# A change to a kernel

A Trainium2 kernel in Tile. Each change is traced through the code before it is run; then its result is given, and at the end why.

## The inputs

From the reference program:

~~~python
kernel_name = 'mk_conv_preact_d4_conv_nchw128_6a3816'
~~~

The reference program's inputs, by name, type and shape:

~~~text
x: float32 [8, 128, 96, 96]
L0_conv_dw_w: float32 [128, 1, 3, 3]
L0_conv_dw_b: float32 [128]
L0_conv_gn_w: float32 [128]
L0_conv_gn_b: float32 [128]
L0_conv_om_w: float32 [216, 128]
L0_conv_om_b: float32 [216]
L1_conv_kernel: float32 [128, 128, 3, 3]
L2_conv_weight: float32 [128, 1, 3, 3]
L2_conv_alpha_x: float32 []
L2_conv_alpha_w: float32 []
L3_conv_kernel: float32 [128, 9, 1, 128]
L3_conv_bias: float32 [128]
~~~

## The kernel

This version passes the check below. Parts that the changes do not touch are left out, as marked.

~~~python
import bisect
import heapq
from contextlib import ExitStack
from types import SimpleNamespace
import concourse.bass as bass
import concourse.tile as tile
from concourse import mybir
from concourse._compat import with_exitstack
from concourse.bass import ds
F32 = mybir.dt.float32
I32 = mybir.dt.int32
AF = mybir.ActivationFunctionType
ALU = mybir.AluOpType
AX = mybir.AxisListType
PSUM = bass.MemoryType.PSUM
DRAM = bass.MemoryType.DRAM
P = 128
NG = 8
GC = P // NG
K2 = 9
GK = NG * K2
RS = 2
NR = 3
RB = 4
CB = 2
CR = RB * CB
TAPS1 = (((3, 4), 7),)
TAPS2 = (((2, 2), 12), ((2, 2), 11))
SIGN_AT, SG, MINUS, TAP, QTAP = -34, 1.55, 3.95, 0.93, 0.82
POOL_AT, MERGE_AT, ACC_AT, LAST_AT = -15, 20, 10, 10
PE_AT, PE_PACE = 10, 3.2
DVE_AT, DVE_PACE = -40, 0.8
L1_AT, L1_PACE = -4, 5.0
SUM_AT = 2
STATS_AT = 59
KEEP12 = 14.0
LAG12 = 4
LG = 4
GN_EPS = 1e-5
# ... lines 40 to 54 stand in the diff
    def __init__(self, pool):
        self.pool, self.tile, self.left = pool, None, 0
class Pool:
    def __init__(self, tiles, in_order):
        self.tiles, self.free, self.in_order = tiles, list(range(len(tiles))), in_order
        self.made, self.given = 0, 0
class Plan:
    HOP = 0.06
    LATE = ("DVE", "POOL")
    SWITCH, KEEP = 0.1, 0.0
    def __init__(self):
        self.pools, self.tasks = {}, []
    def pool(self, name, tiles, in_order=True):
        self.pools[name] = Pool(tiles, in_order)
    def buf(self, name):
        b = Buf(self.pools[name])
        b.number = b.pool.made
        b.pool.made += 1
        return b
    def task(self, engine, cost, fn, deps, prio, uses=(), lag=0.05, shape=None, gap=0.0, first=-1e9, move=0.0):
        t = SimpleNamespace(engine=engine, cost=cost, fn=fn, prio=prio, uses=list(uses), lag=lag, after=[], shape=shape, gap=gap, first=first, move=move)
        t.number, t.wait = len(self.tasks), len(deps)
        for d in deps:
            d.after.append(t)
        for b in t.uses:
            b.left += 1
        self.tasks.append(t)
        return t
    def takes(self, t):
        need = {}
        for b in t.uses:
            if b.tile is None:
                n = need[b.pool] = need.get(b.pool, 0) + 1
# ... lines 88 to 90 left out
    def order(self):
        ready, busy, shape, events, done = {}, {}, {}, [], []
# ... lines 93 to 104 left out
        while True:
            started = True
            while started:
                started = False
                for e, q in ready.items():
# ... lines 110 to 112 left out
                    for k, (prio, _, t) in enumerate(q):
                        if pick is not None and prio > q[pick][0] + self.KEEP:
                            break
                        same = t.shape is None or t.shape == shape.get(e)
# ... lines 117 to 124 left out
                    if t.shape is not None:
                        cost += self.SWITCH if t.shape != shape.get(e) else 0.0
                        shape[e] = t.shape
# ... lines 128 to 192 left out
):
    nc = tc.nc
    N, _, H, W = x.shape
    HW = H * W
    NCH = H // CR
    FB = RB * W
    FC = CR * W
    KT = k3.shape[1]
    PAD3 = KT // 2
    assert H % CR == 0 and FB <= 512
    NB, HC = 2, P // 2
    YB, BR = 16, H // 16
    NQ, QC = 4, P // 4
    def half(j):
        return slice(j * HC, (j + 1) * HC)
    def quarter(j):
        return slice(j * QC, (j + 1) * QC)
# ... lines 210 to 212 left out
    def put_off(to, ap):
        def load():
            with nc.allow_non_contiguous_dma(reason="a few values per partition"):
                nc.sync.dma_start(to, ap)
        late.append(load)
    def load_const(ap, shape, name):
        t = const.tile(shape, F32, name=name)
# ... lines 220 to 223 left out
    idr = const.tile([P, QC], F32, name="idr")
# ... lines 225 to 227 left out
    for r in range(NQ):
        soon.append(lambda r=r: nc.scalar.dma_start(idr[quarter(r), :], c_ident[:QC, :QC]))
        put_off(
            gm4[quarter(r), :].rearrange("c (b k) -> c b k", k=QC), c_gmean[:QC, :QC].unsqueeze(1).to_broadcast([QC, NQ, QC])
        )
    for j in range(NB):
        for b in range(2):
            soon.append(lambda j=j, b=b: nc.scalar.dma_start(
                gmq[quarter(2 * j + b), half(j)].rearrange("c (e k) -> c e k", k=QC),
                c_gmean[:QC, :QC].unsqueeze(1).to_broadcast([QC, 2, QC]),
            ))
    amean = load_const(c_amean, [P, P], "amean")
    w2s = load_const(w2, [P, K2], "w2s")
# ... lines 241 to 245 left out
    dww = load_const(dw_w, [P, K2], "dww")
# ... lines 247 to 254 left out
    def norm_coefs(pool, psum, stats, mean_of, sc, bi, weight=None, bias=None):
# ... lines 256 to 288 left out
    def bank_view(ap):
        return ap[:, :, :FB].rearrange("p b (r w) -> p b r w", w=W)
# ... lines 291 to 294 left out
    def diagonals(pool, weights, name):
        dg = pool.tile([P, K2, P], F32, name=name)
        for t in range(K2):
            nc.vector.tensor_scalar(dg[:, t, :], ident[:], weights[:, t : t + 1], None, ALU.mult)
        return dg
    def layer0_image(x_img, xn, x1, dwd, pool, psum):
# ... lines 301 to 314 left out
        for c in range(NCH):
            ps = psum.tile([P, CB, 512], F32, name="ps_dw", tag="pm")
            for b in range(CB):
                r = c * CR + b * RB
                for t in range(K2):
                    r0, c0 = RS - 1 + r + t // 3, RS - 1 + t % 3
                    nc.tensor.matmul(
                        ps[:, b, :FB],
# ... lines 323 to 325 left out
                        stop=(t == K2 - 1),
                    )
            cols = x1[:, c * FC : (c + 1) * FC]
            nc.scalar.activation(
                cols.rearrange("p (b f) -> p b f", f=FB), ps[:, :, :FB], AF.Identity, bias=dwb[:]
            )
            for b in range(CB):
                nc.vector.bn_stats(st1[:, c * CB + b, :], x1[:, c * FC + b * FB : c * FC + (b + 1) * FB])
# ... lines 334 to 341 left out
    HB = H // NB
    RP = 1
    XR, XW = HB + 2 * RP, W + 2 * RS
    NST = HB // RB
    NF, NQ = 4, 4
    GR = 3 * K2
    HM = NG * GR // 2
    NS = 2 * RS + 1
    flag = const.tile([1, 1], I32, name="flag")
    xmean = const.tile([P, N], F32, name="xmean")
    with ExitStack() as ph:
# ... lines 353 to 357 left out
        xnd = dram.tile([N, BR, YB + 1, P, XW], F32, name="xnd")
        tmp = wp.tile([P, 6, W], F32, name="tmp")
        flat_tmp = tmp[:].rearrange("p k w -> p (k w)")
        dwq, dwp = (
            flat_tmp[:, 4 * P + k * NB * K2 : 4 * P + (k + 1) * NB * K2].rearrange("p (j t) -> p j t", j=NB) for k in range(2)
        )
        dwbq = wp.tile([P, 2], F32, name="dwbq")
        for a in range(2):
            for e in range(2):
                soon.append(lambda a=a, e=e: nc.scalar.dma_start(
                    dwq[quarter(2 * a + e), :, :], dw_w.rearrange("(j h c) t -> h c j t", h=2, c=QC)[a]
                ))
                put_off(dwbq[quarter(2 * a + e), :], dw_b.rearrange("(j h c) o -> j c (h o)", h=2, c=QC)[a])
        gq = flat_tmp[:, 2 * P : 4 * P].rearrange("p (j c) -> p j c", j=NB)
        for a in range(2):
            for e in range(2):
                put_off(gq[quarter(2 * a + e), :, :], c_gmean.rearrange("(j h c) k -> h c j k", h=2, c=QC)[a])
        junk = wp.tile([P, NB, FB], F32, name="junk")
        zero = flat_tmp[:, : RS * XW]
        nc.gpsimd.memset(zero, 0.0)
        dwn = wp.tile([P, NB, 3, 2, QC], F32, name="dwn")
        dwo = wp.tile([P, NB, 3, QC], F32, name="dwo")
        xq = wp.tile([P, XR, NB, XW], F32, name="xq")
        nc.gpsimd.memset(xq[:, :RP, :, :], 0.0)
        nc.gpsimd.memset(xq[:, XR - RP :, :, :], 0.0)
        nc.gpsimd.memset(xq[:, RP : XR - RP, :, :RS], 0.0)
        nc.gpsimd.memset(xq[:, RP : XR - RP, :, RS + W :], 0.0)
        ysum = wp.tile([P, N, 3, BR], F32, name="ysum")
        yq = wp.tile([P, 3], F32, name="yq")
        beyond = wp.tile([P, 2 * N * BR], F32, name="beyond")
        nc.vector.memset(beyond[:], 0.0)
        omg = wp.tile([P, NG * GR], F32, name="omg")
        ombc = wp.tile([P, 2], F32, name="ombc")
        one = wp.tile([1, 1], F32, name="one")
        nc.vector.memset(one[:], 1.0)
        gp8 = wp.tile([P, NG], F32, name="gp8")
        gc8 = wp.tile([P, NB, NG], F32, name="gc8")
        maskf = wp.tile([P, NF], F32, name="maskf")
        Lx = wp.tile([P, NB, YB, NG], F32, name="Lx")
        LyT = wp.tile([P, P], F32, name="LyT")
        sdds = [wp.tile([P, NF, 32], F32, name=f"sdd{k}") for k in range(2)]
        rvs = wp.tile([P, NB, NF], F32, name="rvs")
        sdp = wp.tile([P, NF], F32, name="sdp")
        plan = Plan()
# ... lines 402 to 409 stand in the diff
            pool = pp if psum else wp
            tiles = [pool.tile(shape, F32, name=f"{'ps_' if psum else ''}{name}{k}") for k in range(n)]
            plan.pool(name, tiles, in_order=in_order)
            if name == "y":
                spare = tiles[0][:].rearrange("p q f -> p (q f)")[:, : 6 * W].rearrange("p (k w) -> p k w", w=W)
            if name == "wx":
                bias_in, bias_by_g = (tiles[1][0:1, 0, j].rearrange("p s w -> p (s w)")[:, : 3 * GK] for j in range(2))
                put_off(bias_in, om_b.rearrange("k r -> (k r)").unsqueeze(0))
        def load_rows(i, lo, hi, on=nc.sync, hs=range(2)):
            for h in hs:
                for p in range(2):
                    for j in range(NB):
                        on.dma_start(
                            xq[quarter(2 * h + p), RP + lo : RP + hi, j, RS : RS + W],
                            x[i, j * HC + h * QC : j * HC + (h + 1) * QC, 2 * lo + p : 2 * hi : 2, :],
                        )
        free_rows, first_om = {}, []
        smalls = []
        for i in range(2):
            smalls.append({
                name: wp.tile([P, n], F32, name=f"{name}{i}")
                for name, n in (
                    ("st", NB * NST * 6), ("mv", 2 * NB), ("mean", NB), ("d", NB), ("sd", NB), ("sc", NB), ("bi", NB),
                    ("st1", 3 * NST), ("mv1", 2), ("d1", 8), ("mean1", 1), ("v1", 1), ("sd1", 1), ("scp", 1), ("bip", 1),
                )
            })
        maps = []
        def make_maps(at):
            v = nc.vector
            by_g = lambda t: t.rearrange("p (g c) -> p g c", g=NG)
            def masks():
                v.tensor_reduce(gp8[:], by_g(gmean[:]), AX.X, ALU.add)
                v.tensor_reduce(gc8[:], gq.rearrange("p j (g c) -> p j g c", g=NG), AX.X, ALU.add)
                v.tensor_reduce(
# ... lines 444 to 456 left out
            def places():
                for f in range(NF):
                    v.tensor_scalar(
                        gq[:, 0, f * 32 : (f + 1) * 32].rearrange("p (y g) -> p y g", g=NG),
                        gp8[:].unsqueeze(1).to_broadcast([P, NQ, NG]), maskf[:, f : f + 1], None, ALU.mult,
# ... lines 462 to 466 left out
            t = plan.task(
                "PE", 0.4, lambda: nc.tensor.transpose(b1.tile[:, 0, :P], gq[:, 0, :], ident[:]), [t], at, uses=[b1], lag=0.2,
# ... lines 469 to 476 left out
            t = plan.task("PE", 0.4, bias_rows, [first], at, uses=[b], lag=0.2)
            maps.append(plan.task("DVE", 0.2, lambda: v.tensor_copy(ombc[:HM, :], b.tile[:HM, 0, 0:2]), [t], at, uses=[b]))
        def paced(behind):
            def task(engine, cost, fn, deps, prio, **more):
                return plan.task(engine, cost, fn, deps, prio + behind, **more)
            return task
        def image(i, at, before=()):
# ... lines 484 to 487 left out
            for m in range(0, NST, step):
                rows = (m * RB, (m + step) * RB)
                deps = [t for k in range(m - 1, m + step + 1) for t in free_rows.get((i - 1, k), [])] + list(before)
                when = at + LOAD_AT + 3 * m
                if i:
                    deps += first_om if i == 1 and m >= GATE else []
                    loads += [[task("SP", 5.0, lambda r=rows: load_rows(i, *r), deps, when, lag=0.6, move=3.4)]] * step
# ... lines 495 to 511 left out
            def start_off():
                nc.scalar.activation(off[:, 0], sums[:, 0, :, 0], AF.Identity, scale=-1.0 / (2 * FB))
            prev = []
            for m in range(NST // 2 if on_act else 0):
                for k in range(2):
                    for j in range(NB):
                        t = task(
                            "ACT", 1.12, lambda k=k, m=m, j=j: total_of(k, m, j), loads[2 * m] + prev,
                            at + LOAD_AT + 8 + 6 * m + STATS_LATE,
                        )
                        stats.append(t)
                    if m == k == 0:
                        prev = [task("ACT", 0.25, start_off, stats, at + LOAD_AT + 8 + STATS_LATE)]
            for m in range(0 if on_act else NST):
                for j in range(NB):
                    stats.append(task(
# ... lines 528 to 531 left out
                        loads[m], at + LOAD_AT + 8 + 3 * m,
# ... lines 533 to 535 left out
            def aggr():
                if on_act:
                    n = 1.0 / (NST * FB)
# ... lines 539 to 563 left out
            t = plan.task(
                "PE", 0.7, lambda: means(b1.tile), [t, *ready], -1e6, uses=[b1], lag=0.1,
# ... lines 566 to 568 left out
            t = plan.task(
                "PE", 0.4, lambda: nc.tensor.matmul(b2.tile[:, 0, 0:NB], gmq[:], d[:], start=True, stop=True),
# ... lines 571 to 591 left out
            when = at + NORM_AT + 40
            t = plan.task("ACT", 0.5, spread, [coefs, *maps, *placed[-1:]] + residuals.get(i - 2, []), when)
            b5 = plan.buf("w")
            t = plan.task("PE", 0.5, lambda: to_places(b5.tile), [t], when, uses=[b5], lag=0.2)
            placed.append(plan.task("ACT", 1.2, lambda: diagonal(b5.tile), [t], when, uses=[b5]))
# ... lines 597 to 601 left out
            for k, a in enumerate(todo):
                norms.append(task(
                    "ACT", 0.7, lambda a=a: norm(*a), [coefs], at + NORM_AT + 1.5 * k
# ... lines 605 to 613 left out
            for e in range(BR):
                t = task("SP", 4.0, lambda e=e: copy_rows(e), norms, at + (COPY_AT if i else COPY_LATE) + 5 * e, lag=2.2, move=3.9, **({} if i else {"first": COPY_FROM + 4 * e}))
                copied.setdefault(i, []).append(t)
            for k in range(NST):
                free_rows[i, k] = list(copied[i])
            st1 = small["st1"][:].rearrange("p (k c) -> p k c", k=3)
            outs, stats1 = [], []
            for c in range(NST):
                ps = plan.buf("s" if i == 0 and c % 2 else "w")
                need = (norms[: NB * (c + 2)] if c < NST - 1 else norms) + (ready if i == 0 else [])
                prev = []
                def near(t, ps=ps, c=c):
                    r0, c0 = RP + c * RB, RS - 1 + t
                    for j in range(NB):
                        for h in range(2):
                            nc.tensor.matmul(
                                ps.tile[half(j), h, :FB],
                                dwn[half(h), j, t].rearrange("p e c -> p (e c)"),
                                xq[half(h), r0 : r0 + RB, j, c0 : c0 + W],
                                start=(t == 0),
                                stop=False,
                            )
                def over(t, ps=ps, c=c):
                    c0 = RS - 1 + t
                    for j in range(NB):
                        for p in range(2):
                            r0 = RP + c * RB + 1 - 2 * p
                            for h in range(2):
                                of = quarter(2 * h + p)
                                nc.tensor.matmul(
                                    ps.tile[quarter(2 * j + 1 - p), h, :FB],
                                    dwo[of, j, t],
                                    xq[of, r0 : r0 + RB, j, c0 : c0 + W],
                                    start=False,
# ... lines 648 to 658 stand in the diff
                        free_rows[i, k] = free_rows[i, k] + prev
                x1 = plan.buf("x1")
                def evict(c=c, x1=x1, ps=ps):
                    for h in range(2):
                        nc.scalar.activation(
                            x1.tile[:, h, :], ps.tile[:, h, :FB], AF.Identity, accum_out=st1[:, h, c : c + 1]
                        )
                ev = plan.task("ACT", 1.5, evict, prev, when + 16 - AHEAD, uses=[ps, x1])
                stats1.append(plan.task(
                    "ACT", 0.97,
                    lambda c=c, x1=x1: nc.scalar.activation(
                        junk[:], x1.tile[:], AF.Square, accum_out=st1[:, 2, c : c + 1]
                    ),
                    [ev], when + 18, uses=[x1],
                ))
                def store(c=c, x1=x1):
                    for j in range(NB):
                        for p in range(2):
                            nc.sync.dma_start(
                                x1d[i, j, p].rearrange("(h c) k w -> c h (k w)", h=2)[:, :, c * FB : (c + 1) * FB],
                                x1.tile[quarter(2 * j + p), :, :],
                            )
                outs.append(plan.task("SP", 2.4, store, [ev], when + 18, uses=[x1], lag=2.2, move=1.3))
            mv1, mean1, v1, sd1, scp, bip = (small[k] for k in ("mv1", "mean1", "v1", "sd1", "scp", "bip"))
            d1, mb, sq = (small["d1"][:, a:b] for a, b in ((0, 3), (3, 5), (5, 8)))
            n1 = NST * FB
            def aggr1():
                nc.vector.tensor_reduce(d1, st1, AX.X, ALU.add)
                nc.vector.scalar_tensor_tensor(mb, d1[:, 0:2], 1.0 / n1, dwbq[:], ALU.mult, ALU.add)
            def spread1():
                nc.scalar.activation(sq[:, 0:2], d1[:, 0:2], AF.Square, scale=1.0 / n1, accum_out=sq[:, 2:3])
                nc.scalar.activation(mv1[:, 0:1], d1[:, 2:3], AF.Identity, scale=1.0 / n1)
                nc.scalar.activation(mv1[:, 1:2], sq[:, 2:3], AF.Identity, bias=mv1[:, 0:1], scale=-1.0)
            def sum1(ps):
# ... lines 693 to 706 left out
            when = -1e6
            g = plan.task("DVE", 0.3, aggr1, [*stats1, *constants], when)
            t = plan.task("ACT", 0.7, spread1, [g], when, lag=0.1)
            b3 = plan.buf("w")
            u = plan.task("PE", 0.5, lambda: sum1(b3.tile), [g, *constants], when, uses=[b3])
            t = plan.task("DVE", 0.5, lambda: mid1(b3.tile), [t, u], when, uses=[b3])
            b4 = plan.buf("w")
            t = plan.task(
                "PE", 0.4, lambda: nc.tensor.matmul(b4.tile[:, 0, 0:1], amean[:], v1[:], start=True, stop=True),
                [t], when, uses=[b4],
            )
            t = plan.task(
                "ACT", 1.6, lambda: nc.scalar.activation(sd1[:], b4.tile[:, 0, 0:1], AF.Sqrt, bias=eps[:], scale=0.5),
                [t], when, uses=[b4],
            )
            t = plan.task("DVE", 0.8, lambda: end1(b4.tile), [t], when, uses=[b4])
            slots = {}
            for j in range(BR + 2 * RS):
                slots[j] = plan.buf("xs")
                first = max(j - 2 * RS, 0)
                need = copied[i] + zeros[i]
                when = CH * (i * BR + first) + SHIFT * (j - first) - SLOT_AT
                slots[j].load = task(
# ... lines 730 to 734 left out
                    need, when, uses=[slots[j]], lag=0.6, move=2.4,
                )
            return outs, t, scp, bip, slots
        def chunk(i, dy, made):
            outs, coefs1, scp, bip, slots = made
            n = i * BR + dy
            at = CH * n
# ... lines 742 to 751 left out
            om = plan.buf("om")
            kept = []
            for m in range(2):
                oe = plan.buf("oe")
                evs = []
                for h in range(2):
                    ps = plan.buf("w")
                    def project(ps=ps, m=m, h=h):
                        rows = x1.tile[:].rearrange("p y w -> p (y w)")
                        for b in range(CB):
                            f0 = (h * CB + b) * FB
                            nc.tensor.matmul(
                                ps.tile[:HM, b, :FB], omg[:, m * HM : (m + 1) * HM], rows[:, f0 : f0 + FB], start=True, stop=True
                            )
                    when = at + X1_AT + 9 + OM_STEP * (2 * m + h)
                    t = task("PE", 1.35, project, [ge, *maps], when, uses=[ps, x1], lag=0.5, shape=P)
                    evs.append(plan.task(
                        "ACT", 0.95,
                        lambda ps=ps, oe=oe, m=m, h=h: nc.scalar.activation(
                            oe.tile[:HM].rearrange("p y w -> p (y w)")[:, h * FC : (h + 1) * FC].rearrange("p (b f) -> p b f", b=CB),
                            ps.tile[:HM, :, :FB], AF.Identity, bias=ombc[:HM, m : m + 1],
                        ),
                        [t], when + 2 - AHEAD, uses=[ps, oe],
# ... lines 775 to 780 left out
            moved = [plan.task(
                "SP", 0.6,
                lambda: nc.sync.dma_start(
                    om.tile[:].rearrange("p a k w -> p (a k w)"),
                    omd[n].rearrange("y (g k) w -> (y g) (k w)", g=NG),
                ),
                kept, at + X1_AT + 25, uses=[om], lag=0.6, move=4.6,
            )]
            if n == 0:
                first_om[:] = moved
                for j in range(SLOTS_FROM, BR + 2 * RS):
                    moved[0].after.append(slots[j].load)
                    slots[j].load.wait += 1
            wx = plan.buf("wx")
            cols = lambda ap: ap.rearrange("p k w -> p (k w)")
            tent = {}
            for a, name in ((1, "ty"), (0, "tx")):
                t0, tm, tp = (plan.buf(name) for _ in range(3))
                tent[a] = {0: t0, -1: tm, 1: tp}
                offs = lambda a=a: om.tile[:, a]
                fns = (
                    (lambda o=offs, t=t0: nc.scalar.activation(t.tile[:], o(), AF.Abs), [t0, om]),
# ... lines 803 to 809 left out
                    (lambda o=offs, t=tm: nc.scalar.activation(t.tile[:], o(), AF.Relu, scale=-1.0), [tm, om]),
                    (lambda o=offs, t=tp: nc.scalar.activation(t.tile[:], o(), AF.Relu), [tp, om]),
                )
                prev = []
                for k, (fn, uses) in enumerate(fns):
                    prev = [plan.task("ACT", 1.2 if k == 1 else 0.98, fn, moved + prev, at + X1_AT + 33 + 6 * (1 - a) + k, uses=uses)]
                    tent[a, k] = prev[0]
# ... lines 817 to 821 left out
            def build(where, size, fn, uses, deps=()):
                on, engine, per, over, scratch = where
                steps[0] += 1
                return [plan.task(
                    engine, over + per * size, lambda: fn(on, scratch), list(deps), at + X1_AT + 36 + steps[0], uses=uses, lag=0.1,
                )]
            on_pool = (nc.gpsimd, "POOL", 2.14e-3 * W, 0.19, tmp[:])
            on_dve = (nc.vector, "DVE", 1.1e-3 * W, 0.1, spare)
            def shift(where, d, t):
                ty, v = tent[1][d], d + 1
                t = build(
                    where, K2, lambda on, s: on.tensor_tensor(ty.tile[:], ty.tile[:], om.tile[:, 2], ALU.mult), [ty, om],
                    [tent[1, step[d]], *t],
                )
                tx = tent[0][0]
                t = build(
                    where, K2,
                    lambda on, s: on.tensor_tensor(
                        flat(wx.tile[:, v, :, 1 : NS - 1]), flat(grid(tx)), flat(grid(ty)), ALU.mult
                    ),
                    [tx, ty, wx], [tent[0, 2], *t],
                )
                for e, end_k, end_s, ks, ss in ((-1, 0, 0, 1, 1), (1, 2, NS - 1, 0, 2)):
                    te = tent[0][e]
                    t = build(
                        where, 3,
                        lambda on, s, te=te, end_k=end_k, end_s=end_s: on.tensor_tensor(
                            wx.tile[:, v, :, end_s], grid(te)[:, :, end_k], grid(ty)[:, :, end_k], ALU.mult
                        ),
                        [te, ty, wx], [tent[0, step[e]], *t],
                    )
                    def inner(on, scratch, te=te, ks=ks, ss=ss):
                        part = scratch.rearrange("p (y x) w -> p y (x w)", y=3)
                        on.tensor_tensor(part, flat(grid(te)[:, :, ks : ks + 2]), flat(grid(ty)[:, :, ks : ks + 2]), ALU.mult)
                        to = flat(wx.tile[:, v, :, ss : ss + 2])
                        on.tensor_tensor(to, to, part, ALU.add)
                    t = build(where, 12, inner, [te, ty, wx], t)
                return t
            def fold(where, to, of, first, deps):
                def add(on, scratch):
                    rows = lambda d, a: wx.tile[:, d, a : a + 2].rearrange("p y x w -> p (y x w)")
                    on.tensor_tensor(rows(1, to), rows(1, to), rows(first, of), ALU.add)
                return build(where, 2 * NS, add, [wx], deps)
# ... lines 865 to 870 left out
            known = (up, upper, lower, lower, lower)
            total = plan.buf("s")
            adds = []
            def add_all(weights, of, first, last):
                for r in range(NQ):
                    for f in range(NF):
                        rows32 = slice(32 * r, 32 * r + 32)
                        nc.tensor.matmul(
                            total.tile[32 * f : 32 * f + 32, r, :FB], weights(rows32, f), of(rows32, f), start=first, stop=last
# ... lines 880 to 882 left out
            adds.append(plan.task(
                "PE", 0.83,
# ... lines 885 to 889 left out
                [mid.load, placed[i]], at, uses=[total, mid], lag=0.5, shape=32,
# ... lines 891 to 894 left out
            for sy in range(NS):
                wb = plan.buf("wb")
                d, y = places[sy]
                cp = plan.task(
                    "ACT", 0.62,
                    lambda wb=wb, d=d, y=y: nc.scalar.activation(
                        wb.tile[:, : NS * W], wx.tile[:, d, y].rearrange("p x w -> p (x w)"), AF.Identity
                    ),
                    known[sy], at + SHIFT * (sy - 1) - AHEAD, uses=[wb, wx], lag=0.1,
                )
                slot = slots[dy + sy]
                last_chunk = n == N * BR - 1
                on_pool_k = LAST_ON_POOL if last_chunk else EACH_ON_POOL if n >= FROM_CHUNK else ()
                sx = 0
                while sx < NS:
                    shared = k in on_pool_k
                    m = PAIR if not shared and sx + PAIR <= NS and not any(k + e in on_pool_k for e in range(PAIR)) else 1
                    pr = plan.buf(("oe" if last_chunk else "oe") if shared else "pr")
                    when = at + SHIFT * sy + SHIFT / NS * sx
                    def mul(wb=wb, pr=pr, slot=slot, sx=sx, m=m):
                        rows = slot.tile[:, :, sx : sx + W]
                        parts, *free = rows.ap
                        nc.vector.tensor_tensor(
                            pr.tile[:, :m],
                            wb.tile[:, sx * W : (sx + m) * W].rearrange("p (s w) -> p s w", s=m).unsqueeze(2).to_broadcast([P, m, GC, W]),
                            bass.AP(rows.tensor, rows.offset, [parts, [1, m], *free]),
                            ALU.mult,
                        ) if m > 1 else nc.vector.tensor_tensor(
                            pr.tile[:, 0],
                            wb.tile[:, sx * W : (sx + 1) * W].unsqueeze(1).to_broadcast([P, GC, W]),
                            rows,
                            ALU.mult,
                        )
                    def mul_pool(pr=pr, slot=slot, sx=sx, d=d, y=y):
                        nc.gpsimd.tensor_tensor(
                            pr.tile[:],
                            wx.tile[:, d, y, sx].unsqueeze(1).to_broadcast([P, GC, W]),
                            slot.tile[:, :, sx : sx + W],
# ... lines 933 to 939 stand in the diff
                        k += 1
                        adds.append(plan.task(
                            "PE", 0.82,
                            lambda pr=pr, last=(k == NS * NS), e=e, shared=shared: add_all(
                                lambda rows32, f: idr[rows32, :],
                                lambda rows32, f: (pr.tile if shared else pr.tile[:, e])[rows32, 4 * f : 4 * f + 4, :],
                                False, last,
                            ),
                            [t, adds[-1]], when + SHIFT / NS * e + 2, uses=[pr, total], lag=0.5, shape=32,
                        ))
                    sx += m
            y = plan.buf("y")
            ev = plan.task(
                "ACT", 1.5,
                lambda: nc.scalar.activation(
                    y.tile[:], total.tile[:, :, :FB], AF.Identity, accum_out=ysum[:, i, 0, dy : dy + 1]
                ),
                [adds[-1]], at + CH - AHEAD, uses=[total, y],
            )
            for h in range(2):
                squares.setdefault(i, []).append(plan.task(
                    "ACT", 0.95,
                    lambda h=h: nc.scalar.activation(
                        junk[:], y.tile[:, 2 * h : 2 * h + 2, :], AF.Square, accum_out=ysum[:, i, 1 + h, dy : dy + 1]
                    ),
                    [ev], at + CH + 6, uses=[y],
                ))
            for f in range(NF):
                def store(f=f):
                    to = y1[i, dy].rearrange("y p w -> (y p) w").rearrange("(r l f c) w -> f l r (c w)", r=NQ, l=32, f=NF)
                    nc.sync.dma_start(to[f], y.tile[32 * f : 32 * f + 32])
                plan.task("SP", 0.6, store, [ev], at + CH + 3, uses=[y], lag=2.2, move=0.65)
            return lower
        neg1 = wp.tile([P, 1], F32, name="neg1")
        nc.vector.memset(neg1[:], -1.0)
        def y_stats(i, at):
# ... lines 976 to 986 left out
            t = plan.task(
                "PE", 0.4, lambda: nc.tensor.matmul(b.tile[:, 0, 0:2], LyT[:], yq[:, 0:2], start=True, stop=True), [t], at,
# ... lines 989 to 1004 left out
        ready = [plan.task("ACT", 0.55 * len(soon), lambda: [load() for load in soon], [], -1e6, lag=3.0)]
        ready = [plan.task("DVE", 3.6, prepare, ready, -1e6)]
        constants = [plan.task("SP", 0.6, load, [], CH * -BR - 29, lag=3.0) for load in late]
        zeros = {}
        for i in range(N):
            zeros[i] = [
                plan.task(
                    "SP", 0.6,
                    lambda i=i, d=d, y=y: nc.sync.dma_start(
                        xnd[i, d : d + RS, y].rearrange("d c w -> c d w"), zero.rearrange("p (d w) -> p d w", w=XW)
                    ),
                    [], CH * (i - 1) * BR - 28, lag=2.2, move=0.45,
# ... lines 1017 to 1019 left out
        make_maps(CH * -BR + 20)
        made = {0: image(0, -CH * BR)}
        for i in range(N):
            for dy in range(BR):
                loaded = chunk(i, dy, made[i])
                if dy == 0 and i + 1 < N:
                    made[i + 1] = image(i + 1, CH * BR * i, [] if i or not HOLD else loaded)
            y_stats(i, CH * BR * (i + 1) + 20)
# ... lines 1028 to 1034 left out
        t = plan.task("PE", 0.4, lambda: nc.tensor.transpose(pt.tile[:1, 0, :P], m1[:], ident[:]), [t], -1e6, uses=[pt], lag=0.1)
# ... lines 1036 to 1039 left out
    with tc.If(far > 0), ExitStack() as ph:
# ... lines 1041 to 1043 left out
        pg = ph.enter_context(tc.tile_pool(name="pg", bufs=2, space=PSUM))
        TH, TW = H + 3, W + 3
        Q = 4 * GC
# ... lines 1047 to 1068 left out
        with tc.For_i(0, N) as i:
# ... lines 1070 to 1084 left out
            with tc.For_i(0, BR) as d:
                nc.vector.tensor_copy(ycur[:], yfirst[:])
                nc.vector.tensor_scalar(yfirst[:], yfirst[:], 1.0, None, ALU.add)
                with tc.For_i(0, YB) as y:
                    xr = gs.tile([P, W], F32, name="xr")
                    nc.sync.dma_start(xr[:], x1d[:].rearrange("(y d) c w -> y d c w", d=BR)[ds(y, 1), ds(d, 1)].rearrange("o p c w -> (o p c) w"))
                    om = pg.tile([P, CB, 512], F32, name="om", tag="pm")
                    nc.tensor.matmul(om[:W, 0, : 3 * GK], xr[:], omw[:], start=True, stop=True)
                    loc = gs.tile([W, 3, GK], F32, name="loc")
                    nc.vector.tensor_tensor(
                        loc[:], om[:W, 0, : 3 * GK].rearrange("p (j k) -> p j k", j=3), ombr[:], ALU.add
# ... lines 1096 to 1120 left out
                    for q in range(4):
                        wy = (fr if q // 2 else fo)[:, 1, :]
                        wx = (fr if q % 2 else fo)[:, 0, :]
                        nc.vector.tensor_tensor(wq[:, :, q], wy, wx, ALU.mult)
# ... lines 1125 to 1134 left out
                    nc.vector.tensor_tensor(
                        gv,
                        gv,
                        wq[:].rearrange("p k q -> p (k q)").unsqueeze(2).to_broadcast([W, GK * 4, GC]),
# ... lines 1139 to 1155 left out
        for i in range(N):
            st = gs.tile([P, NCH * CB, 6], F32, name="st")
            for c in range(NCH):
# ... lines 1159 to 1163 left out
                for b in range(CB):
                    nc.vector.bn_stats(st[:, c * CB + b, :], yr[:, b * FB : (b + 1) * FB])
# ... lines 1166 to 1177 left out
    with ExitStack() as ph:
        wx = ph.enter_context(tc.tile_pool(name="wx", bufs=1))
# ... lines 1180 to 1182 left out
        plan = Plan()
        plan.KEEP = KEEP12
        NP1 = CR // 2
        NP2 = NCH // 2
        PR, NS = 2 * CR, 2
        plan.pool("pq", [pp.tile([P, NQ, 512], F32, name="pq_C")])
        plan.pool("pd", [pp.tile([P, CB, 512], F32, name="pd_C")])
        plan.pool("v", [pv.tile([P, 2, 256], F32, name=f"pv_C{k}") for k in range(2)], in_order=False)
        for name, n, shape in (
            ("yw", 3, [P, CR + 2, W + 2]), ("d", 2, [P, 4, NP1, W + 2]),
            ("sg", 1, [P, PR + 2, W]), ("th", 1, [P, PR + 2, W]), ("xq", 2, [P, PR + 2, W + 2]),
            ("ac", 2, [P, CB, FB]), ("q", 2, [P, FB]), ("o", 2, [P, NQ, FB]), ("pt", 8, [P, CB, FB]),
        ):
            pool = wx if name in ("yw", "d", "sg", "th") else wp
            tiles = [pool.tile(shape, F32, name=f"{name}C{k}") for k in range(n)]
# ... lines 1198 to 1208 left out
        wsg = wp.tile([P, K2], F32, name="wsg")
        wth = wp.tile([P, K2], F32, name="wth")
        dgs = [wp.tile([P, K2, QC], F32, name=name) for name in ("dgv", "dgx")]
        def tap_weights(at, before):
# ... lines 1213 to 1221 left out
            def quarter_mean():
                nc.vector.tensor_scalar(gm4[:], gm4[:], 1.0 / NQ, None, ALU.mult)
            plan.task("DVE", 0.3, quarter_mean, before, at)
            s = plan.task("DVE", 0.4, both, [s], at)
            return [s] + [
                plan.task("DVE", 0.16, lambda a=(dg, w, t): diagonal(*a), [s], at)
                for dg, w in zip(dgs, (wsg, w2s)) for t in range(K2)
# ... lines 1229 to 1263 left out
        def centre(i, coefs, deps, prio):
# ... lines 1265 to 1270 left out
            centres[i] = [
                plan.task(
                    "POOL", 0.45, lambda k=k, op=op: nc.gpsimd.tensor_tensor(to[:, k - 1, :], km1[:, k, 1, :], sdi[:], op),
# ... lines 1274 to 1277 left out
        smalls = [
            {
                name: wp.tile([P, n], F32, name=f"{name}C{i}")
                for name, n in (
                    ("st2", NCH * CB * 6), ("st3", NQ * NP2 * 6), ("wc", 1),
                    *((f"{a}_{b}", 1) for a in ("mean", "v", "sd", "sc", "bi") for b in "yv"), ("mv_v", 2),
                    ("mv_o", 2 * NQ), ("d_o", NQ), ("mean_o", 1), ("sd_o", 1),
# ... lines 1285 to 1288 left out
        CENTER = K2 // 2
        all_taps = [(0, t) for t in range(K2) if t != CENTER] + [(1, t) for t in range(K2)]
# ... lines 1291 to 1295 left out
        def edge(tile_, c, last):
            if c == 0:
                nc.gpsimd.memset(tile_[:, 0, :], 0.0)
            if c == last:
                n = tile_.shape[1]
                nc.gpsimd.memset(tile_[:, n - 1, :], 0.0)
        uncentred = {}
        def group_coefs(i, kind, mv, deps, prio):
# ... lines 1304 to 1309 left out
            t = plan.task(
                "PE", 0.4, lambda: nc.tensor.matmul(b1.tile[:, 0, 0:1], gmean[:], mv[:, 0:1], start=True, stop=True),
# ... lines 1312 to 1316 left out
            t = plan.task(
                "PE", 0.4, lambda: nc.tensor.matmul(b2.tile[:, 0, 0:1], gmean[:], v[:], start=True, stop=True),
# ... lines 1319 to 1332 left out
        def y_coefs(i, prio, before=()):
            return group_coefs(i, "y", ymv[:, i, :], list(before), prio)
        def conv_chunk(i, c, coefs, at, before):
# ... lines 1336 to 1340 left out
            def load():
# ... lines 1342 to 1349 left out
            t = plan.task("SP", 1.3, load, [], at - 60, uses=[yw], lag=3.0)
            if c in (0, NCH - 1):
                t = plan.task("POOL", 0.2, lambda: edge(yw.tile[:], c, NCH - 1), [t], at - 20, uses=[yw])
# ... lines 1353 to 1359 left out
            for k, a, b, op in ((1, 1, 2, ALU.add), (0, 0, 2, ALU.subtract), (3, 1, 3, ALU.subtract), (2, 2, 1, ALU.subtract)):
                made[k] = plan.task(
                    "POOL", 0.92,
# ... lines 1363 to 1370 left out
            flat = lambda ps: ps.tile[:].rearrange("p a b -> p (a b)")[:, :FB]
# ... lines 1372 to 1377 left out
            for m, k in enumerate((1, 0, 3, 2)):
                ms[k] = plan.buf("v")
                last = [plan.task(
                    "PE", 2.05, lambda ps=ms[k], k=k: products(ps, k), [made[k], weights1[-1], *centres[i]] + last,
                    at + L1_PACE * m, uses=[ms[k], d], lag=0.4,
                    shape=P,
# ... lines 1384 to 1430 left out
        def tap_pair(i, p, norms, at, n_pools, n_pe):
# ... lines 1432 to 1437 left out
            near = norms[max(2 * p - 1, 0) : 2 * p + 3]
            later = at + 20
            readers = [
                plan.task("ACT", SG, lambda: nc.scalar.activation(sg.tile[:, :n, :], v, AF.Sign), near, at + SIGN_AT, uses=[sg]),
                plan.task(
                    "ACT", SG + 0.05, lambda: nc.scalar.activation(th.tile[:, :n, :], v, AF.Tanh, scale=alx[:]), near,
# ... lines 1444 to 1446 left out
            t = plan.task(
                "POOL", MINUS,
# ... lines 1449 to 1456 left out
            signs = plan.task("POOL", MINUS, plus, [t], at + SIGN_AT + 5, uses=[sg, th, xq])
# ... lines 1458 to 1462 left out
            def tap_pe(src, t, first):
                for j in range(NQ):
                    for b in range(NQ):
                        t_, rows, cols = rows_from(src, t, b * RB, RB)
                        nc.tensor.matmul(
                            pq.tile[quarter(b), j, :FB], dgs[src][quarter(j), t, :], t_[quarter(j), rows, cols],
                            start=first, stop=False,
                        )
            def merge(parts, last):
                for j in range(NQ):
                    for b in range(NQ):
                        nc.tensor.matmul(
                            pq.tile[quarter(b), j, :FB], idr[quarter(j), :], parts[b // CB].tile[quarter(j), b % CB, :],
# ... lines 1476 to 1486 left out
            def on_pool(h, at, taps):
                parts, sums = [], []
                for k, (_, t) in enumerate(taps):
                    pt = plan.buf("pt")
                    done = plan.task(
# ... lines 1492 to 1495 left out
                        near, at + POOL_AT + k, uses=[pt],
                    )
                    readers.append(done)
                    if k:
                        done = plan.task(
                            "POOL", 1.8,
# ... lines 1502 to 1507 left out
            def on_dve(h, at, taps):
                pd = plan.buf("pd")
                last = plan.task(
                    "ACT", 0.8,
                    lambda: nc.scalar.activation(bank_view(pd.tile), rows8(0, CENTER, h), AF.Identity, scale=s["wc"][:]),
                    near, at + DVE_AT - 2, uses=[pd], lag=0.1,
                )
                readers.append(last)
                for k, (src, t) in enumerate(taps):
                    last = plan.task(
                        "DVE", TAP, lambda src=src, t=t: tap_dve(src, t, h, pd),
                        near + ([signs] if src else []) + [last], at + DVE_AT + DVE_PACE * k, uses=[pd] + ([xq] if src else []),
# ... lines 1520 to 1524 left out
                t = plan.task(
                    "ACT", 0.8,
                    lambda: nc.scalar.activation(ac.tile[:], pd.tile[:, :, :FB], AF.Identity, bias=s["mean_v"][:]),
# ... lines 1528 to 1536 left out
            prev = []
            for k, (src, t) in enumerate(pe_taps):
                prev = [plan.task(
                    "PE", QTAP, lambda src=src, t=t, k=k: tap_pe(src, t, k == 0),
                    near + ([signs] if src else []) + prev, at + PE_AT + PE_PACE * k, uses=[pq] + ([xq] if src else []), lag=0.3,
                    shape=QC,
                )]
                if not src:
                    readers += prev
                if k == 0:
                    first = prev
            added = plan.task(
                "PE", QTAP, lambda: merge([a for a, _ in sums], False), first + [t for _, ts in sums for t in ts],
                at + MERGE_AT, uses=[pq] + [a for a, _ in sums], lag=0.3, shape=QC,
            )
            t = plan.task(
                "PE", QTAP, lambda: merge([a for a, _ in dves], True), [t for _, t in dves] + prev + [added], later + LAST_AT,
                uses=[pq] + [a for a, _ in dves], lag=0.3, shape=QC,
            )
            o = plan.buf("o")
            t = plan.task(
                "ACT", 1.5, lambda: nc.scalar.activation(o.tile[:], pq.tile[:, :, :FB], AF.Identity), [t], later + LAST_AT,
                uses=[pq, o],
            )
            def store():
                for b in range(NQ):
                    f0 = (p * NQ + b) * FB
                    nc.sync.dma_start(
                        x3[i].rearrange("(j c) f -> c j f", c=QC)[:, :, f0 : f0 + FB], o.tile[quarter(b), :, :]
                    )
            plan.task("SP", 2.4, store, [t], later + LAST_AT, uses=[o], lag=2.5)
            st = s["st3"][:].rearrange("p (j c k) -> p j c k", j=NQ, k=6)
            stats = [
# ... lines 1570 to 1572 left out
                for j in range(NQ)
            ]
            return readers + [dves[0][1], dves[1][1]], stats
        def out_coefs(i, stats, at):
            s = smalls[i % 2]
            mv, d, mean, sd = s["mv_o"][:].rearrange("p (j k) -> p j k", k=2), s["d_o"], s["mean_o"], s["sd_o"]
            st = s["st3"][:].rearrange("p (j f) -> p j f", j=NQ)
            def aggr():
                for j in range(NQ):
# ... lines 1582 to 1584 left out
            def means(ps):
                nc.tensor.matmul(ps[:, 0, 0:NQ], gm4[:], mv[:, :, 0], start=True, stop=True)
                for j in range(NQ):
                    nc.tensor.matmul(ps[quarter(j), 1, 0:1], gm4[:, quarter(0)], mv[:, j, 0:1], start=True, stop=True)
            def mid(ps):
                nc.vector.tensor_copy(mean[:], ps[:, 1, 0:1])
                for j in range(NQ):
                    add_square(d[:, j : j + 1], ps, j, mv[:, j, 0:1], mv[:, j, 1:2])
            def variances(ps):
                for j in range(NQ):
# ... lines 1595 to 1602 left out
            t = plan.task("PE", 0.7, lambda: means(b1.tile), [t], at, uses=[b1])
            t = plan.task("DVE", 0.7, lambda: mid(b1.tile), [t], at, uses=[b1])
            b2 = plan.buf("v")
            t = plan.task("PE", 0.5, lambda: variances(b2.tile), [t], at, uses=[b2])
# ... lines 1607 to 1649 left out
    with ExitStack() as ph:
        wx = ph.enter_context(tc.tile_pool(name="wxD", bufs=1))
        size = [P, N, LG, W]
        xts, xgs = [wx.tile(size, F32, name="xtD0")], [wx.tile(size, F32, name="xgD0")]
# ... lines 1654 to 1658 left out
        for h, (a, b) in enumerate(halves):
            rows_in.append(wx.tile([P, b - a, WR], F32, name=f"row{h}"))
            nc.vector.memset(rows_in[h][:], 0.0)
            trs.append([wx.tile([P, 2, b - a, VR], F32, name=f"tr{k}_{h}") for k in range(3)])
# ... lines 1663 to 1671 left out
        def pair(h):
            pa, pb, m2 = state[h]
            nf = m2.shape[1]
# ... lines 1675 to 1698 left out
        def load(g, queue=nc.sync):
# ... lines 1700 to 1712 left out
        with tc.manual_schedule():
            load(0, nc.gpsimd)
            load(1)
            for i in range(N):
                norm(0, i)
            for n, (g, r, h) in enumerate(order + [(None, 0, h) for h in range(len(halves))]):
# ... lines 1719 to 1760 left out
                if k == 0 and g > 0 and g + 1 < H // LG:
                    load(g + 1)
# ... lines 1763 to 1770 left out
):
    import numpy as np
    def by_kind(a):
        a = np.asarray(a)[: NG * K2 * 3].reshape(NG, K2 * 3, -1)
        kinds = (a[:, 0 : 2 * K2 : 2], a[:, 1 : 2 * K2 : 2], a[:, 2 * K2 :])
        return np.stack([k.reshape(GK, -1) for k in kinds])
    _, _, H, W = x.shape
    f = np.float32
    gk = np.arange(GK)
    px, py = (gk % 3 - 1).astype(f), (gk % K2 // 3 - 1).astype(f)
    res = np.arange(NR)
    sx, sy = (p[:, None] + (res - p[:, None] + 1) % NR - 1 for p in (px, py))
    ch = np.arange(P)
    sel = np.zeros((P, len(shift_places()), P), f)
    for n, (y, x_) in enumerate(shift_places()):
        reach = (abs(py - y) <= 1) & (abs(px - x_) <= 1)
        sel[:GK, n] = (gk[:, None] // K2 == ch[None, :] // GC) & reach[:, None]
    first = (gk // K2) * (H + 3) * (W + 3) + 2 * (W + 3) + 2
    return {
        "x": x,
        "dw_w": np.asarray(L0_conv_dw_w).reshape(P, K2),
# ... lines 1792 to 1796 left out
        "k1": np.asarray(L1_conv_kernel).transpose(1, 2, 3, 0).reshape(P, K2, P),
        "w2": np.asarray(L2_conv_weight).reshape(P, K2),
# ... lines 1799 to 1806 left out
        "c_shift": np.concatenate([px[:, None] - sx, py[:, None] - sy], 1).astype(f),
# ... lines 1808 to 1810 left out
def kernel(**inputs):
# ... lines 1812 to 1816 left out
    for name, a in _arrays(**inputs).items():
        a = np.ascontiguousarray(a)
        arrays[f"in_{name}"] = a
        args.append(nc.dram_tensor(f"in_{name}", a.shape, mybir.dt.from_np(a.dtype), kind="ExternalInput").ap())
    args.append(nc.dram_tensor("out_0", inputs["x"].shape, F32, kind="ExternalOutput").ap())
# ... lines 1822 to 1825 left out
~~~

## The check

Each version is built for the chip and then run in the instruction-level simulator with its race detector on. The run must end, and the outputs must be finite and agree with the reference within bounds. A version can fail by a data race, a semaphore race, a deadlock, NaN or inf, wrong values, a read of memory that it has not written, or a refusal by the build. The simulator fills memory that was never written with NaN and refuses most reads of bytes that still belong to an earlier tile. Tile gives a tile its slot at its first write; tiles of one tag take their slots in the order in which the code first writes them, while other ready work may be reordered; a deadlock over slots is found when the kernel is built.

## Change 1, to the kernel above

~~~diff
--- before.py
+++ after.py
@@ -40,15 +40,15 @@
 def shift_places():
     every = [(sy, sx) for sy in range(-RS, RS + 1) for sx in range(-RS, RS + 1)]
     return sorted(every, key=lambda s: (s[0] % NR, s[1] % NR))
-CONV_COST = 0.66, 0.8
-CH, SHIFT, PE_KEEP = 47.0, 8.6, 2.0
-LOAD_AT, NORM_AT, COPY_AT, COPY_LATE, COPY_FROM = -140, -90, -20, 220, 52
-CONV_AT, CONV_STEP, CONV_PACE = -60, 20, 1.5
+CONV_COST = 1.98, 0.65
+CH, SHIFT, PE_KEEP = 47.0, 9.2, 2.0
+LOAD_AT, NORM_AT, COPY_AT, COPY_LATE, COPY_FROM = -200, -90, -50, 220, 52
+CONV_AT, CONV_STEP, CONV_PACE = -160, 20, 1.5
 X1_AT, OM_STEP, SLOT_AT = -140, 4.0, 35
 BEHIND, AHEAD, CONV_BEHIND = 40, 60, 40
 HOLD, BEHIND1 = False, 40
 GATE, SLOTS_FROM = 12, 0
-LAST_ON_POOL, EACH_ON_POOL, POOL_W = (4, 7, 10, 13, 16, 19, 22), (16,), 20
+LAST_ON_POOL, EACH_ON_POOL, POOL_W = (4, 7, 10, 13, 16, 19, 22), (19,), 20
 PAIR, FROM_CHUNK = 1, 6
 STATS_ON_ACT, STATS_LATE = True, 0
 class Buf:
@@ -402,8 +402,8 @@
         plan.SWITCH, plan.KEEP = 0.2, PE_KEEP
         for name, n, shape, psum, in_order in (
             ("s", 1, [P, NQ, 512], True, True), ("wb", 2, [P, 512], True, True), ("w", 1, [P, CB, 512], True, False),
-            ("xs", 5, [P, GC, XW], False, True), ("pr", 3, [P, 1, GC, W], False, True), ("y", 1, [P, NQ, FB], False, True),
-            ("om", 1, [P, 3, K2, W], False, True), ("ty", 4, [P, K2, W], False, True), ("tx", 4, [P, K2, W], False, True),
+            ("xs", 5, [P, GC, XW], False, True), ("pr", 4, [P, 1, GC, W], False, True), ("y", 1, [P, NQ, FB], False, True),
+            ("om", 1, [P, 3, K2, W], False, True), ("ty", 3, [P, K2, W], False, True), ("tx", 3, [P, K2, W], False, True),
             ("wx", 2, [P, 3, 3, NS, W], False, True), ("x1", 2, [P, NB, FB], False, False),
             ("x1c", 1, [P, YB, W], False, True), ("oe", 2, [P, YB, W], False, False),
         ):
@@ -648,11 +648,11 @@
                                     stop=(t == 2),
                                 )
                 when = at + CONV_AT + CONV_STEP * c
-                for k in range(6):
+                for k in range(4):
                     prev = [task(
-                        "PE", CONV_COST[k // 3], lambda t=k % 3, tap=(near, over)[k // 3]: tap(t), need + prev,
+                        "PE", CONV_COST[min(k, 1)], lambda k=k, near=near, over=over: over(k - 1) if k else [near(t) for t in range(3)], need + prev,
                         when + CONV_PACE * k + (CONV_BEHIND - BEHIND if i else 0), uses=[ps], lag=0.5,
-                        shape=HC if k < 3 else QC,
+                        shape=QC if k else HC,
                     )]
                 for k in (c - 1, c, c + 1):
                     if (i, k) in free_rows:
@@ -933,7 +933,7 @@
                             ALU.mult,
                         )
                     if shared:
-                        t = plan.task("POOL", 3.65, mul_pool, [*known[sy], slot.load], when - POOL_W, uses=[wx, pr, slot], lag=0.1)
+                        t = plan.task("POOL", 2.95, mul_pool, [*known[sy], slot.load], when - POOL_W, uses=[wx, pr, slot], lag=0.1)
                     else:
                         t = plan.task("DVE", 0.06 + 1.66 * m, mul, [cp, slot.load], when, uses=[wb, pr, slot], lag=0.1)
                     for e in range(m):
~~~

### Trace

1. The hunks, in order.
   - Constants: `CONV_COST`, `SHIFT`, `LOAD_AT`, `COPY_AT` and `CONV_AT` alter estimated costs and priorities of image and chunk tasks.
   - `EACH_ON_POOL` moves from `(16,)` to `(19,)`: product 19 of each chunk from 6 on but the last goes to GpSimd and takes an "oe" buffer; product 16 returns to VectorE there and takes "pr".
   - Pools: "pr" 3 to 4 tiles of `[P, 1, GC, W]`; "ty" and "tx" 4 to 3 tiles of `[P, K2, W]`.
   - Convolution loop: six PE tasks become four, one holding all three `near` taps, then three `over` taps. It touches "w" or "s" PSUM, `dwn`, `dwo`, `xq` and `free_rows`.
   - The cost of `mul_pool` goes from 3.65 to 2.95.

2. Space. Per partition, one "pr" tile adds 16·W·4 = 64·W bytes. Two tent tiles removed free 2·9·W·4 = 72·W bytes. The net is −8·W, so SBUF shrinks for every W. PSUM is unchanged: "s" 4 banks, "wb" 2, "w" 2, which is 8 in all. No space refusal arises.

3. Convolution tasks by hand. The new callable is `lambda k=k, near=near, over=over: over(k - 1) if k else [near(t) for t in range(3)]`.
   - k=0 calls near(0), near(1), near(2).
   - k=1 calls over(0), k=2 over(1), k=3 over(2).
   The old list was near(0..2), over(0..2), so within one buffer the matmul sequence is identical. Could late binding pick another chunk's `near`? Both functions are default arguments of the lambda, and they carry `ps=ps, c=c` themselves. The comprehension reads `near` from the lambda's own parameter. `CONV_COST[min(k, 1)]` indexes 0 or 1 of a two-element tuple. The labels `shape=QC if k else HC` match a 64-row `near` and a 32-row `over`.

4. Accumulation flags. `start=(t == 0)` sits in near(0), which for each h covers half(0) and half(1) of bank h, so all four quadrants. Could a later start clear a partial sum? For one h the two starts are on partitions 0–63 and 64–127; the Trainium skill's PSUM page says the clear covers the bank times the quadrants written, so these are disjoint. near(1), near(2) and all `over` calls pass no start, and each `over` output is one quarter that near(0) already wrote. `stop=(t == 2)` still falls in k=3. Sums are complete.

5. Row tiles in one bank. `near` with h uses SBUF rows half(h) and writes bank h only, so two row halves go to two banks. `over` with p=0 and p=1 uses different row quarters, both into bank h, but writes quarter(2j+1) and quarter(2j). For a fixed quadrant and h, does the row tile change? The quadrant fixes p, and h with p fixes the row quarter `2 * h + p`; j only moves the column. So all `over` writes to one bank × quadrant come from one row tile. Between `near` and `over` the tiling changes as before, in the same order. The regrouping puts no new pair of writers side by side within a buffer.

6. What hangs off the removed tasks. After the loop, `prev` is over(2), chained through `need + prev`. `free_rows[i, k] + prev` and the evict's `prev` therefore still follow every tap. The next image's loads depend on `free_rows` of m−1 to m+step, so all readers of those `xq` rows precede the overwrite, whatever `LOAD_AT = -200` says. Each tap still depends on `norms[: NB * (c + 2)]`, which covers the row below chunk c. No stale or early read follows.

7. Can a convolution hold "w" and wait for ever? All four tasks share `need`, satisfied before k=0 takes the single tile; k=1..3 wait only on their predecessor. The evict then needs an "x1" buffer, freed by the Square and by the store, neither of which takes "w". For odd c of image 0 the buffer is "s", in order; those buffers are made in image(0), before any chunk makes `total`. Earlier priorities cannot close a cycle.

8. Three tents in a pool that had four. One chunk makes `t0, tm, tp = (plan.buf(name) for _ in range(3))` for ty and again for tx. Does any task need a fourth at once? The longest live set in a chunk is three of each, and every `shift` uses only these. Chunk 0 takes tiles 0, 1, 2; chunk 1's first Abs waits for a free one; a middle chunk, say 8, makes numbers 24–26 and the last does the same. The ACT chain `fn, moved + prev` takes them in creation order, so the in-order rule is met. Chunk n's releases depend on its own om, tents and "wx" (two tiles). Does a holder of chunk n's tents wait on chunk n+1's? The builds name only `tent` of their own chunk. "om" has one tile, and `shift` reads `om.tile[:, 2]` in every direction, so chunk n+1's om arrives only after those reads. No cycle appears.

9. Are tent values overwritten too soon? The printed readers list their buffers in `uses`: `[ty, om]`, `[tx, ty, wx]`, `[te, ty, wx]`. In `inner`, `te` and `ty` are both listed. The tent lines 803 to 809 are partly left out; the printed ones list t0, tm, tp. Release counts cover the printed reads.

10. Product 19. k=19 is sy=3, sx=4; k=16 was sy=3, sx=1. `mul_pool` reads `wx.tile[:, d, y, sx]` with sx=4 below NS=5 and slot columns 4 to 4+W, and XW = W+4, so the last index is in bounds. Output goes to an "oe" tile `[P, YB, W]`, with YB = 16 = GC, all of it written. The operands are SBUF tiles, legal on GpSimd. `known[3]` and `slot.load` are dependencies, and d, y are bound by default arguments. The add picks `pr.tile` rather than `pr.tile[:, e]` through `shared=shared`, giving `[rows32, 4f:4f+4, :]`. Outside the last chunk, product 16 takes the VectorE path, reading `wb.tile[:, W:2W]`, which the copy filled through `NS * W`.

11. "oe" starvation. Two out-of-order tiles serve `om` evictions and `mul_pool`. Chunks n and n+1 could each hold one. Chunk n's add for k=19 waits for `adds[-1]`, fed by "pr", "wb" and slots of chunk n, none of which needs a new "oe" before it. A later projection waits, then proceeds. In the last chunk seven products share "oe", with `LAST_ON_POOL` unchanged. Changed `SHIFT` spreads their priorities further in the same order of k, so an early k is still preferred. Lines 88–90 and 117–124, the exact pick rule, are left out. A remaining doubt is whether k=7 and k=10 could both be taken before k=4; k=4 has sy=0 and the earliest slot, which works against it.

12. Four "pr" tiles. Buffers are numbered in loop order and consumed by adds in the same order. With k=19 absent from "pr", product 20 has the next number, and it waits on nothing held by "pr" beyond earlier products. A fourth tile only loosens.

13. Aliased scratch under new timing. `spare` is the "y" tile and `tmp` also carries `zero`, `gq` and `dwq`. Could an earlier convolution put a scratch write ahead of a reader? The choice between `on_dve` and `on_pool` and lines 1017–1019 are left out. In printed lines the `zeros` stores keep `CH * (i - 1) * BR - 28` and the builds keep `at + X1_AT + 36`; CH and X1_AT are unchanged. `bias_by_g` in wx tile 1 is read by `bias_rows`, and projection depends on `maps`, so that read comes first. The image-1 load, with `LOAD_AT` at −200, competes with `zeros` for SP, a small residual risk.

14. Weighing. No certain fault was found. The riskiest new access is the regrouped taps accumulating in one "w" buffer and the reuse of "ty"/"tx" tiles; `need + prev` closes the first and the `uses` lists with the ACT chain close the second. What remains is a schedule-dependent clash over aliased scratch or "oe" in unseen lines. The forecast is a pass.

Verdict before the run: it passes the check (chance of passing: 88 in 100).

### Result

The version passed the check.

## Why change 1 passed

A near version read memory that it had not written, or went out of bounds:

~~~text
RuntimeError: Attempt to read data for psum tensor ps_w0_126 (id: 4) accessed memory that's partially uninitialized
~~~

From that version to this one:

~~~diff
--- before.py
+++ after.py
@@ -42,12 +42,12 @@
     return sorted(every, key=lambda s: (s[0] % NR, s[1] % NR))
 CONV_COST = 1.98, 0.65
-CH, SHIFT, PE_KEEP = 47.0, 8.6, 2.0
-LOAD_AT, NORM_AT, COPY_AT, COPY_LATE, COPY_FROM = -140, -90, -20, 220, 52
-CONV_AT, CONV_STEP, CONV_PACE = -60, 20, 1.5
+CH, SHIFT, PE_KEEP = 47.0, 9.2, 2.0
+LOAD_AT, NORM_AT, COPY_AT, COPY_LATE, COPY_FROM = -200, -90, -50, 220, 52
+CONV_AT, CONV_STEP, CONV_PACE = -160, 20, 1.5
 X1_AT, OM_STEP, SLOT_AT = -140, 4.0, 35
 BEHIND, AHEAD, CONV_BEHIND = 40, 60, 40
 HOLD, BEHIND1 = False, 40
 GATE, SLOTS_FROM = 12, 0
-LAST_ON_POOL, EACH_ON_POOL, POOL_W = (4, 7, 10, 13, 16, 19, 22), (16,), 20
+LAST_ON_POOL, EACH_ON_POOL, POOL_W = (4, 7, 10, 13, 16, 19, 22), (19,), 20
 PAIR, FROM_CHUNK = 1, 6
 STATS_ON_ACT, STATS_LATE = True, 0
@@ -651,5 +651,5 @@
                 for k in range(4):
                     prev = [task(
-                        "PE", CONV_COST[min(k, 1)], lambda k=k: over(k - 1) if k else [near(t) for t in range(3)], need + prev,
+                        "PE", CONV_COST[min(k, 1)], lambda k=k, near=near, over=over: over(k - 1) if k else [near(t) for t in range(3)], need + prev,
                         when + CONV_PACE * k + (CONV_BEHIND - BEHIND if i else 0), uses=[ps], lag=0.5,
                         shape=QC if k else HC,
~~~

The place most easily broken is the regrouped convolution task. `image` defines `near` and `over` afresh for each `c`, while the task callables are stored in `plan` and called later. A Python lambda looks up a free name when it is called. The line that keeps it right is `lambda k=k, near=near, over=over: ...`, which fixes this chunk's functions; they in turn carry `ps=ps, c=c`. The base kernel did the same with `tap=(near, over)[k // 3]`.

The near version had `lambda k=k: over(k - 1) if k else ...`. Every stored convolution task of an image then ran the last `c`'s `near` and `over`, writing that chunk's `ps` (in image 0, where the last `c` is 11, the "s" tile), while `evict` kept its own `ps=ps` and, for an even `c` of image 0, read the "w" tile, which its taps had not filled. The message fits: `ps_w0_126` is the "w" tile and is "partially uninitialized". Earlier small matmuls into "w" could account for the part already written; the message does not name the reader, so `evict` is the likely one. The other differing hunk only moves priorities and the shared product.

Late binding is Python's rule, visible in the code; the refusal of unwritten bytes is the check's. Start flags, `need + prev` and the `uses` lists keep the sums and buffer reuse ordered.

The trace in hindsight. The forecast was right. Step 3 decided it: it asked "Could late binding pick another chunk's `near`?" and closed this with the default arguments, the exact difference from the near version.

The recounts hold: −8·W bytes, 8 PSUM banks, tents 24–26 for chunk 8, product 19 at sy=3, sx=4.

Step 11 left the pick order of "oe" open because of left-out lines and partly guessed that k=4 comes first; step 13 left the scratch aliases and the choice of engine open. The pass settles for the simulator that neither deadlocked, raced nor gave wrong values in this schedule. It settles nothing about the chip.

To carry over. When a loop stores callables that a plan runs later, check that each function redefined per iteration which a stored lambda would look up by its free name is fixed at creation, for example as a default argument, not only the index; otherwise all of them may write the last iteration's PSUM buffer.
